# A change to a kernel

A Trainium2 kernel in raw Bass. Each change is traced through the code before it is run; then its result is given, and at the end why.

## The inputs

From the reference program:

~~~python
kernel_name = 'mk_adj_preln_d1_adj_r2_369c6d'
~~~

The reference program's inputs, by name, type and shape:

~~~text
x: float32 [64, 128, 128]
adj: float32 [64, 128, 128]
L0_gnn_w_se: float32 [3, 128]
L0_gnn_b_se: float32 [3]
L0_gnn_conv1_w: float32 [128, 128, 1]
L0_gnn_bn1_g: float32 [128]
L0_gnn_bn1_b: float32 [128]
L0_gnn_bn1_m: float32 [128]
L0_gnn_bn1_v: float32 [128]
L0_gnn_conv2_w: float32 [128, 128, 17]
L0_gnn_bn2_g: float32 [128]
L0_gnn_bn2_b: float32 [128]
L0_gnn_bn2_m: float32 [128]
L0_gnn_bn2_v: float32 [128]
L0_gnn_w_msg: float32 [128, 128]
L0_gnn_b_msg: float32 [128]
L0_gnn_w_ih: float32 [384, 256]
L0_gnn_b_ih: float32 [384]
L0_gnn_w_hh: float32 [384, 128]
L0_gnn_b_hh: float32 [384]
~~~

## The kernel

This version passes the check below. Parts that the changes do not touch are left out, as marked.

~~~python
from contextlib import ExitStack
import concourse.bass as bass
from concourse import mybir
F32 = mybir.dt.float32
F32R = mybir.dt.float32r
ALU = mybir.AluOpType
ACT = mybir.ActivationFunctionType
P = 128
NB = 64
GB = 8
NG = NB // GB
GW = GB * P
NCH = 2
# ... lines 14 to 16 left out
HALF, QUART = P // 2, P // 4
# ... lines 18 to 26 left out
R, Z, N = 0, 1, 2
def IH(gate, part):
    return NT + 1 + 2 * gate + part
def HH(gate):
    return NT + 7 + gate
NBLK = NT + 10
# ... lines 33 to 37 left out
MW = P + 4
# ... lines 39 to 43 left out
def gnn_kernel(nc, x_first, x_nm, x_t, adj_t, w_in, w_conv, w_gate, par_in, row_in, bias_in, ln_rows, slot_rows, out):
    ctx = ExitStack()
    with ctx:
        def sb(name, shape, dt=F32):
            return ctx.enter_context(nc.sbuf_tensor(name, shape, dt))
        def sem(name):
            return ctx.enter_context(nc.semaphore(name))
# ... lines 51 to 59 left out
        wt_hi = sb("wt_hi", [P, NBLK, P], F32R)
        wt_lo = sb("wt_lo", [P, NBLK, P], F32R)
        w_a = sb("w_a", [P, P + MW])
        xin = sb("xin", [P, GB, P])
        stats = sb("stats", [P, GB, 6])
# ... lines 65 to 83 left out
        xc_hi = sb("xc_hi", [P, GW], F32R)
        xc_lo = sb("xc_lo", [P, GW], F32R)
# ... lines 86 to 89 left out
        turned = sb("turned", [P, GB, SLOT], F32R)
        rows = sb("rows", [P, 4, P], F32R)
        msg = sb("msg", [P, GB, P])
        mask = sb("mask", [P, GB, P])
        aff = sb("aff", [P, GB, P])
        n_hi = sb("n_hi", [P, P, GB], F32R)
        n_lo = sb("n_lo", [P, P, GB], F32R)
        xts = [sb(f"xt{i}", [P, GW]) for i in range(3)]
        hn = xts[2][:].rearrange("p (j c) -> p j c", c=P)
        gn = [sb(f"gn{c}", [P, CW]) for c in range(NCH)]
        gate = sb("gate", [P, 8, CW])
        gr, gz, gd, ob = ([gate[:, 2 * i + c, :] for c in range(NCH)] for i in range(4))
        early = gate[:].rearrange("p k n -> p (k n)")
        w2 = sb("w2", [P, TAPS, P])
        col_ln = w2[:, 0:2 * GB, :].rearrange("p (k j) c -> p k (j c)", k=2)
        wg = early[:, 0:9 * P].rearrange("p (k c) -> p k c", c=P)
        fb = early[:, 9 * P:17 * P].rearrange("p (k c) -> p k c", c=P)
        fbb = early[:, 17 * P:21 * P].rearrange("p (k c) -> p k c", c=P)
        fab = early[:, 21 * P:29 * P].rearrange("p (k r c) -> p k r c", r=2, c=P)
        ps = ctx.enter_context(nc.psum_tensor("ps", [P, 8, CW], F32))
        x_landed, xh_landed, wa_landed, w2a_landed, w2b_landed, wg_landed, par_landed, row_landed, bias_landed, mask_landed = (
            sem("x_landed"), sem("xh_landed"), sem("wa_landed"), sem("w2a_landed"), sem("w2b_landed"),
            sem("wg_landed"), sem("par_landed"), sem("row_landed"), sem("bias_landed"), sem("mask_landed"))
        xt_landed = [sem(f"xt_landed{i}") for i in range(3)]
        rows_stored, col_landed = sem("rows_stored"), sem("col_landed")
        out_stored = [sem(f"out_stored{c}") for c in range(NCH)]
        pair_landed = [sem(f"pair_landed{r}") for r in range(2)]
        pair_summed = [sem(f"pair_summed{r}") for r in range(2)]
        out_filled = sem("out_filled")
        out_added = [sem(f"out_added{c}") for c in range(NCH)]
        idle_set = sem("idle_set")
        pool_set, ident_ready, pool_par, par_ready, row_ready, pads_set = (
            sem("pool_set"), sem("ident_ready"), sem("pool_par"), sem("par_ready"), sem("row_ready"),
            sem("pads_set"))
        row_split, sums_ready, wt_hi_ready, wt_lo_ready = (
            sem("row_split"), sem("sums_ready"), sem("wt_hi_ready"), sem("wt_lo_ready"))
        stats_ready, mv_ready, vpe_ready, scale_ready, rstd_ready, hn_ready, centred, h_hi_ready = (
            sem("stats_ready"), sem("mv_ready"), sem("vpe_ready"), sem("scale_ready"), sem("rstd_ready"),
            sem("hn_ready"), sem("centred"), sem("h_hi_ready"))
        half_stats, mv_first, vpe_first, rstd_first, hn_first, h_hi_first = (
            sem("half_stats"), sem("mv_first"), sem("vpe_first"), sem("rstd_first"), sem("hn_first"), sem("h_hi_first"))
        ht_ps, hf_ready, hg_ready, h_lo_ready = (
            sem("ht_ps"), sem("hf_ready"), sem("hg_ready"), sem("h_lo_ready"))
        conv1_ps, c_ready, u_ready, vtb_ready, vtu_ready = (
            sem("conv1_ps"), sem("c_ready"), sem("u_ready"), sem("vtb_ready"), sem("vtu_ready"))
        v_hib_ready, v_hiu_ready, v_lob_ready, v_lou_ready = (
            sem("v_hib_ready"), sem("v_hiu_ready"), sem("v_lob_ready"), sem("v_lou_ready"))
        conv2_ps, mbs_ready, mb_ready, y_ready, xc_hi_ready, xc_lo_ready = (
            sem("conv2_ps"), sem("mbs_ready"), sem("mb_ready"), sem("y_ready"), sem("xc_hi_ready"),
            sem("xc_lo_ready"))
        msg_ps, raw_ready, s_ready, msg_ready, s_steps, slots_ready, rows_ps, rows_ready = (
            sem("msg_ps"), sem("raw_ready"), sem("s_ready"), sem("msg_ready"), sem("s_steps"), sem("slots_ready"), sem("rows_ps"),
            sem("rows_ready"))
        turned_ready, turned_stored, rows_landed = sem("turned_ready"), sem("turned_stored"), sem("rows_landed")
        zeros_set = sem("zeros_set")
        slot_hi, slot_lo, slot_sq = sem("slot_hi"), sem("slot_lo"), sem("slot_sq")
        dist_ps, e_ready, a_ready, nmp_ps, n_hi_ready, n_lo_ready = (
            sem("dist_ps"), sem("e_ready"), sem("a_ready"), sem("nmp_ps"), sem("n_hi_ready"), sem("n_lo_ready"))
        half_set, held_ready, stay_ready, kept_ready = (
            sem("half_set"), sem("held_ready"), sem("stay_ready"), sem("kept_ready"))
        ghn_ps, r_ps, gin_ps, z_ps, ghn_ready, r_ready, z_ready = (
            sem("ghn_ps"), sem("r_ps"), sem("gin_ps"), sem("z_ps"), sem("ghn_ready"), sem("r_ready"),
            sem("z_ready"))
        rg_ready, v_ready, cand_ready, diff_ready, zd_ready, out_ready = (
            sem("rg_ready"), sem("v_ready"), sem("cand_ready"), sem("diff_ready"),
            sem("zd_ready"), sem("out_ready"))
# ... lines 156 to 159 left out
        def bank(i):
            return ps[:, i, :]
        def cols(c):
            return slice(c * CW, (c + 1) * CW)
        LAST = NCH * (NG - 1) + 1
        PART_BANKS = ((3, 4, 5, 6), (3, 4, 5, 6), (0, 1, 2, 7))
        PART_COLS = (slice(0, CW), slice(CW, CW + QW), slice(CW + QW, GW))
# ... lines 167 to 172 left out
        def stored(k, n=1):
            return wt_hi[:, k:k + n, :], wt_lo[:, k:k + n, :]
# ... lines 175 to 178 left out
        LOTS = [
# ... lines 180 to 191 left out
            (wg[:, 0:6, :], IH(0, 0), 6),
# ... lines 193 to 195 left out
        def distances(engine, g):
# ... lines 197 to 216 left out
            hi = left[:, :, 0:6].rearrange("p b (r k) -> p b r k", k=3)
            lo = left[:, :, 6:12].rearrange("p b (r k) -> p b r k", k=3)
            engine.wait_ge(s_steps, base + 5)
            engine.tensor_scalar(sq[:], sq[:], -0.5, None, ALU.mult).then_inc(s_steps, 1)
            engine.tensor_copy(halves[:, :, :, 0, :], hi.bitcast(F32)).then_inc(s_steps, 1)
            engine.wait_ge(s_steps, base + 7)
            engine.tensor_copy(left[:, :, 12], sq[:]).then_inc(s_steps, 1)
            engine.tensor_copy(halves[:, :, :, 1, :], lo.bitcast(F32)).then_inc(s_steps, 1)
# ... lines 225 to 230 left out
        def _(sp):
            sp.dma_start(xin[:, 0:4, :], x_first[0, :, 0:4, :]).then_inc(xh_landed, 16)
            sp.dma_start(xin[:, 4:8, :], x_first[0, :, 4:8, :]).then_inc(x_landed, 16)
            sp.dma_start(w_a[:], w_in).then_inc(wa_landed, 16)
            sp.dma_start(w2[:, 0:8, :], w_conv[:, 0:8, :]).then_inc(w2a_landed, 16)
            sp.dma_start(w2[:, 8:TAPS, :], w_conv[:, 8:TAPS, :]).then_inc(w2b_landed, 16)
            for r in range(2):
                sp.dma_start(fab[:, :, r, :], pairs[:, :, r, :]).then_inc(pair_landed[r], 16)
            sp.dma_start(wg, w_gate).then_inc(wg_landed, 16)
            sp.dma_start(bias[:], bias_in).then_inc(bias_landed, 16)
            sp.dma_start(mask[:], adj_t[0]).then_inc(mask_landed, 16)
# ... lines 242 to 252 left out
                sp.wait_ge(turned_ready, done + 1)
                upto(sp, rows_landed, 80 * done)
                for i in range(4):
                    ns = slice(32 * i, 32 * i + 32)
                    sp.dma_start(slot_rows.rearrange("(i s) q n -> s q i n", s=SLOT)[:, :, :, ns],
                                 turned[ns].bitcast(F32).rearrange("s (q i) n -> s q i n", q=2)).then_inc(turned_stored, 16)
                sp.wait_ge(turned_stored, 64 * (done + 1))
                sp.wait_ge(dist_ps, g)
                sp.wait_ge(zeros_set, 1)
                for i in range(4):
                    first = SLOT * i
                    sp.dma_start(right_rows[first:first + KD, :, i * P:(i + 1) * P].bitcast(F32),
                                 slot_rows[first + KD:first + 2 * KD]).then_inc(rows_landed, 16)
                sp.dma_start(rows[:, 0:4:2, :].bitcast(F32), slot_rows).then_inc(rows_landed, 16)
            sp.wait_ge(hn_ready, NCH)
            sp.wait_ge(hn_first, 2)
            sp.dma_start(xin[:], x_first[1]).then_inc(x_landed, 16)
# ... lines 270 to 280 stand in the diff
            for g in range(1, NG):
                if g > BY_TRANSPOSE:
                    factor_loads(g)
                if g + 2 < NG:
                    if g > 2:
                        sp.wait_ge(hf_ready, NCH * g)
                    sp.dma_start(xts[(g + 2) % 3][:], x_t[g + 2]).then_inc(xt_landed[(g + 2) % 3], 16)
                if g + 1 < NG:
                    sp.wait_ge(a_ready, NCH * (g + 1))
                    sp.dma_start(mask[:], adj_t[g + 1]).then_inc(mask_landed, 16)
                    sp.dma_start(out[g], x_t[g]).then_inc(out_filled, 16)
                if g + 3 < NG:
                    sp.wait_ge(stats_ready, g + 3)
                    sp.dma_start(xin[:], x_nm[g + 1]).then_inc(x_landed, 16)
                if g + 2 < NG:
                    column_rows(g + 2)
            for p in range(3):
                sp.wait_ge(out_ready, LAST + p)
                sp.dma_start(out[NG - 1, :, PART_COLS[p]], part_of(ob, p)).then_inc(out_stored[min(p, 1)], 16)
            sp.wait_ge(out_stored[0], 16)
            sp.wait_ge(out_stored[1], 16 * 2)
            sp.wait_ge(out_added[0], 16 * (NG - 1))
            sp.wait_ge(out_added[1], 16 * (NG - 1))
        @block.gpsimd
        def _(pool):
# ... lines 306 to 321 left out
            def ln_scale_first(step):
                tiles = (slice(0, 4), slice(4, GB), slice(0, GB))[step]
# ... lines 324 to 327 left out
                pool.tensor_tensor(rstd[:, tiles], vpe[:, tiles], neg_half[:, tiles], ALU.pow).then_inc(rstd_first, 1)
# ... lines 329 to 334 left out
            def affine_power():
                pool.wait_ge(par_landed, 16)
# ... lines 337 to 357 left out
            pool.wait_ge(row_landed, 32)
# ... lines 359 to 368 left out
            for g in range(1, NG):
                if g + 1 < NG:
# ... lines 371 to 374 left out
                for c in range(NCH):
                    pool.wait_ge(out_ready, NCH * (g - 1) + c + 1)
                    pool.dma_start(out[g - 1, :, cols(c)], ob[c], accum_op=ALU.add).then_inc(out_added[c], 16)
        @block.scalar
        def _(act):
            act.dma_start(par[:, 0:NPAR], par_in).then_inc(par_landed, 16)
            act.dma_start(row_raw[0:1, :], row_in).then_inc(row_landed, 16)
            act.dma_start(row_raw[32:33, :], row_in).then_inc(row_landed, 16)
            def lot_high(n):
                source, first, count = LOTS[n]
                if n == 0:
                    act.wait_ge(wa_landed, 16)
                elif n == 1:
                    act.wait_ge(w2b_landed, 16)
# ... lines 389 to 392 left out
                elif n == 6:
                    act.wait_ge(w2a_landed, 16)
                elif n == 8:
                    act.wait_ge(pair_summed[1], 16)
                elif n == 11:
                    act.wait_ge(wg_landed, 16)
                act.activation(wt_hi[:, first:first + count, :], source, ACT.Copy).then_inc(wt_hi_ready, 1)
            def ln_rows_first(g, tiles):
                act.wait_ge(rstd_ready, g + 1)
                upto(act, ht_ps, NCH * g)
                for j in tiles:
                    last = act.activation(hn[:, j, :], xin[:, j, :], ACT.Identity, bias=nmr[:, j:j + 1],
                                          scale=rstd[:, j:j + 1])
                if j == GB - 1:
                    last.then_inc(hn_ready, NCH)
            def h_rows_first():
                for c, src in ((0, 6), (1, 7)):
                    act.wait_ge(ht_ps, c + 1)
                    act.activation(h_hi[0][:, cols(c)], bank(src), ACT.Relu).then_inc(h_hi_first, 1)
            def hf_rows_first():
                for c, src in ((0, 6), (1, 7)):
                    act.wait_ge(h_lo_ready, c + 1)
                    act.activation(hf[0][:, cols(c)], bank(src), ACT.Relu).then_inc(hf_ready, 1)
            def by_graphs(g, c, src):
                upto(act, msg_ps, g)
                act.activation(hg[:, :, c * HALF:(c + 1) * HALF], bank(src).rearrange("p (n b) -> p b n", b=GB),
                               ACT.Relu).then_inc(hg_ready, 1)
            def h_high(g, c):
                act.wait_ge(hf_ready, NCH * g + c + 1)
                upto(act, z_ps, NCH * (g - 2) + c + 1)
                act.activation(h_hi[g % 2][:, cols(c)], hf[g % 2][:, cols(c)], ACT.Copy).then_inc(h_hi_ready, 1)
            def graphs_of(g, c):
                act.wait_ge(msg_ps, g)
                act.activation(hg[:, :, c * HALF:(c + 1) * HALF],
                               hf[g % 2][:, cols(c)].rearrange("p (n b) -> p b n", b=GB),
                               ACT.Copy).then_inc(hg_ready, 1)
            def h_rows(g, c, src):
                act.wait_ge(ht_ps, NCH * g + c + 1)
                upto(act, diff_ready, NCH * (g - 2) + c + 1)
                upto(act, z_ps, NCH * (g - 2) + c + 1)
                act.activation(h_hi[g % 2][:, cols(c)], bank(src), ACT.Relu)
                act.activation(hf[g % 2][:, cols(c)], bank(src), ACT.Relu).then_inc(hf_ready, 1)
            def conv1_rows(g, c, src):
# ... lines 436 to 439 left out
                act.activation(cp[:, 4 + c * HALF:4 + (c + 1) * HALF, :],
                               bank(src).rearrange("p (n b) -> p n b", b=GB), ACT.Relu,
# ... lines 442 to 451 left out
            def v_high_u(g, part):
                hi = v_hi[:, 3:9].rearrange("p (u v) l b -> p u v l b", v=3)
                if part == 0:
                    act.wait_ge(u_ready, g + 1)
                    upto(act, conv2_ps, 9 * g)
                    act.activation(hi[:, :, 0, 1:1 + VN, :], u[:, :, every(1, VN), :],
# ... lines 458 to 460 left out
                for i in range(2):
                    act.activation(hi[:, i, 1:3, 1:1 + VN, :], vtu[:, i], ACT.Copy).then_inc(v_hiu_ready, 1)
# ... lines 463 to 471 left out
            def messages(g, first=0):
# ... lines 473 to 480 left out
                upto(act, nmp_ps, NCH * g)
# ... lines 482 to 487 left out
            def slots_first(step):
                left, right = slots[:, 0], slots[:, 1]
                halves = right[:, :, 0:12].rearrange("p b (r h k) -> p b r h k", r=2, h=2)
                hi = left[:, :, 0:6].rearrange("p b (r k) -> p b r k", k=3)
                lo = left[:, :, 6:12].rearrange("p b (r k) -> p b r k", k=3)
                if step == 0:
                    act.wait_ge(s_ready, 2)
                    act.wait_ge(pool_set, 5)
                    act.activation(hi, s_sb[:, :, 0:3].unsqueeze(2).broadcast_to([P, GB, 2, 3]),
                                   ACT.Copy).then_inc(slot_hi, 1)
                elif step == 1:
                    act.wait_ge(slot_hi, 1)
                    act.activation(halves[:, :, :, 0, :], hi.bitcast(F32), ACT.Copy)
                    act.wait_ge(slot_sq, 3)
                    act.activation(left[:, :, 12], sq[:], ACT.Copy).then_inc(slot_hi, 1)
                    act.wait_ge(slot_lo, 1)
                    act.activation(halves[:, :, :, 1, :], lo.bitcast(F32), ACT.Copy)
                else:
                    act.wait_ge(slot_lo, 2)
                    act.activation(right[:, :, 14:16], left[:, :, 12:14].bitcast(F32), ACT.Copy).then_inc(slots_ready, 1)
            def factor_rows(g):
                act.wait_ge(rows_ps, g + 1)
                upto(act, dist_ps, g)
                act.activation(rows[:], bank(7).rearrange("p (k n) -> p k n", n=P), ACT.Copy).then_inc(rows_ready, 1)
# ... lines 512 to 517 stand in the diff
                                       ACT.Exp, scale=2.0).then_inc(e_ready, 1)
                    return
                act.activation(aff[:].rearrange("p (q i) n -> p i q n", i=4),
                               ps[:, 3:7, 0:2 * P].rearrange("p i (q n) -> p i q n", n=P), ACT.Exp,
                               scale=2.0).then_inc(e_ready, 2)
            def n_high(g, c, src):
                act.wait_ge(nmp_ps, NCH * g + c + 1)
                upto(act, z_ps, NCH * g)
                act.activation(n_hi[:, :, 4 * c:4 * c + 4], bank(src).rearrange("p (b n) -> p n b", n=P),
                               ACT.Copy).then_inc(n_hi_ready, 1)
            def xc_high(g):
                act.wait_ge(y_ready, 7 * g + 7)
                for c in range(NCH):
                    act.activation(xc_hi[:, cols(c)], y[:, cols(c)], ACT.Relu).then_inc(xc_hi_ready, 1)
            def ghn_rows(g, c):
                act.wait_ge(ghn_ps, NCH * g + c + 1)
                upto(act, out_ready, NCH * (g - 1) + c + 1)
                act.activation(gn[c][:], bank(3), ACT.Identity, bias=par[:, HN:HN + 1],
                               scale=0.5).then_inc(ghn_ready, 1)
            def reset_rows(g, c):
                act.wait_ge(r_ps, NCH * g + c + 1)
                upto(act, rg_ready, NCH * (g - 1) + c + 1)
                act.activation(gr[c], bank(4), ACT.Tanh, bias=par[:, HR:HR + 1], scale=0.5).then_inc(r_ready, 1)
            def update_rows(g, c):
                act.wait_ge(z_ps, NCH * g + c + 1)
                upto(act, zd_ready, NCH * (g - 1) + c + 1)
                act.activation(gz[c], bank(6), ACT.Tanh, bias=par[:, HZ:HZ + 1], scale=0.5).then_inc(z_ready, 1)
# ... lines 545 to 549 left out
            def part_reset(p):
                act.wait_ge(r_ps, LAST + p)
                act.activation(part_of(gr, p), part_bank(p, 1), ACT.Tanh, bias=par[:, HR:HR + 1],
                               scale=0.5).then_inc(r_ready, 1)
            def part_update(p):
                act.wait_ge(z_ps, LAST + p)
# ... lines 556 to 568 left out
            act.wait_ge(row_landed, 32)
# ... lines 570 to 627 left out
            for g in range(1, NG):
                ahead = g + 1 < NG
# ... lines 630 to 673 left out
                    v_high_u(g + 1, 0)
                    v_high_u(g + 1, 1)
                    reset_rows(g, 1)
                    raw_messages(g + 1)
            act.wait_ge(half_set, 1)
            part_reset(0)
            part_update(0)
            part_ghn(1)
            part_candidate(0)
            part_ghn(2)
            part_update(1)
            part_update(2)
            part_reset(1)
            part_reset(2)
            part_candidate(1)
            part_candidate(2)
# ... lines 690 to 696 stand in the diff
                dve.wait_ge(hn_first, 3)
                upto(dve, vpe_ready, 2 * (g - 2))
                for j in range(GB):
                    last = dve.bn_aggr(mv[:, j, :], stats[:, j, :])
                last.then_inc(mv_ready, 1)
                dve.wait_ge(mv_ready, g - 1)
                dve.wait_ge(rstd_first, 3)
                upto(dve, scale_ready, g - 2)
                dve.tensor_scalar(vpe[:], mv[:, :, 1], EPS, None, ALU.add).then_inc(vpe_ready, 1)
                upto(dve, rows_stored, 16 * (g - 2))
                dve.tensor_copy(scale[:, 0, :], mv[:, :, 0]).then_inc(vpe_ready, 1)
            def ln_apply(g, c):
                dve.wait_ge(col_landed, 16 * (g - 1))
                dve.wait_ge(xt_landed[g % 3], 16 * ((g - 2) // 3 + 1))
                dve.wait_ge(diff_ready, NCH * (g - 2) + c + 1)
                dst = hf[g % 2][:, cols(c)]
                dve.tensor_tensor(dst, xts[g % 3][:, cols(c)], col_ln[:, 0, cols(c)],
                                  ALU.subtract).then_inc(centred, 1)
# ... lines 715 to 725 stand in the diff
                dve.tensor_tensor(wt_lo[:, first:first + count, :], source, wt_hi[:, first:first + count, :],
                                  ALU.subtract).then_inc(wt_lo_ready, 1)
            def h_low(g, c):
                if g == 1:
                    dve.wait_ge(hf_ready, NCH * g + c + 1)
                else:
                    dve.wait_ge(h_hi_ready, NCH * (g - 2) + c + 1)
                upto(dve, z_ps, NCH * (g - 2) + c + 1)
                dve.tensor_tensor(h_lo[g % 2][:, cols(c)], hf[g % 2][:, cols(c)], h_hi[g % 2][:, cols(c)],
                                  ALU.subtract).then_inc(h_lo_ready, 1)
            def some_moments(tiles):
                for j in range(tiles.start, tiles.stop):
                    last = dve.bn_aggr(mv[:, j, :], stats[:, j, :])
                last.then_inc(mv_first, 1)
            def ln_first(step, tiles):
                dve.wait_ge(mv_first, step + 1)
                dve.tensor_scalar(vpe[:, tiles], mv[:, tiles, 1], EPS, None, ALU.add).then_inc(vpe_first, 1)
            def offset(tiles):
                dve.scalar_tensor_tensor(out=nmr[:, tiles], in0=mv[:, tiles, 0], scalar=-1.0, in1=rstd[:, tiles],
                                         op0=ALU.mult, op1=ALU.mult).then_inc(rstd_ready, 1)
            def hn_rows_first(tiles):
                for j in range(tiles.start, tiles.stop):
                    last = dve.tensor_scalar(hn[:, j, :], xin[:, j, :], mv[:, j, 0:1], rstd[:, j:j + 1],
                                             ALU.subtract, ALU.mult)
                last.then_inc(hn_first, 1)
            def h_low_first(c, src):
                dve.wait_ge(h_hi_first, c + 1)
                dve.scalar_tensor_tensor(out=h_lo[0][:, cols(c)], in0=bank(src), scalar=0.0,
                                         in1=h_hi[0][:, cols(c)], op0=ALU.max,
# ... lines 755 to 782 left out
            def v_low_u(g, part):
                hi = v_hi[:, 3:9].rearrange("p (u v) l b -> p u v l b", v=3)
                lo = v_lo[:, 3:9].rearrange("p (u v) l b -> p u v l b", v=3)
                dve.wait_ge(v_hiu_ready, 3 * g + 1 + part)
                if part == 0:
                    dve.tensor_tensor(lo[:, :, 0, 1:1 + VN, :], u[:, :, every(1, VN), :], hi[:, :, 0, 1:1 + VN, :],
                                      ALU.subtract).then_inc(v_lou_ready, 1)
                else:
                    i = part - 1
                    dve.tensor_tensor(lo[:, i, 1:3, 1:1 + VN, :], vtu[:, i], hi[:, i, 1:3, 1:1 + VN, :],
# ... lines 793 to 801 left out
            def add_h(g):
                dve.wait_ge(mb_ready, 2 * g + 2)
                upto(dve, xc_lo_ready, NCH * g)
                upto(dve, xc_hi_ready, NCH * g)
# ... lines 806 to 823 left out
            def xc_low(g, c):
                dve.wait_ge(xc_hi_ready, NCH * g + c + 1)
                upto(dve, z_ps, NCH * (g - 1) + c + 1)
                dve.scalar_tensor_tensor(out=xc_lo[:, cols(c)], in0=y[:, cols(c)], scalar=0.0, in1=xc_hi[:, cols(c)],
                                         op0=ALU.max, op1=ALU.subtract).then_inc(xc_lo_ready, 1)
            def raw_messages(g):
                dve.wait_ge(msg_ps, g + 1)
                dve.wait_ge(bias_landed, 16)
# ... lines 832 to 839 left out
                dve.wait_ge(nmp_ps, NCH * g)
# ... lines 841 to 846 left out
            def masked(g, c):
                dve.wait_ge(e_ready, 2 * g + c + 1)
                dve.wait_ge(mask_landed, 16 * (g + 1))
                bs = slice(4 * c, 4 * c + 4)
                dve.tensor_tensor(aff[:, bs, :], aff[:, bs, :], mask[:, bs, :], ALU.mult).then_inc(a_ready, 1)
            def n_low(g, c, src):
                dve.wait_ge(n_hi_ready, NCH * g + c + 1)
                upto(dve, z_ps, NCH * g)
                bs = slice(4 * c, 4 * c + 4)
                dve.tensor_tensor(n_lo[:, :, bs], bank(src).rearrange("p (b n) -> p n b", n=P), n_hi[:, :, bs],
                                  ALU.subtract).then_inc(n_lo_ready, 1)
            def reset(g, c):
# ... lines 859 to 863 left out
                dve.wait_ge(gin_ps, NCH * g + c + 1)
                dve.tensor_tensor(gn[c][:], bank(5), gn[c][:], ALU.add).then_inc(v_ready, 1)
# ... lines 866 to 870 left out
                              slots[:, :, :, 0:KD].bitcast(F32).rearrange("p k b s -> p b k s")).then_inc(turned_ready, 1)
            def slots_low_first(step):
                left = slots[:, 0]
                s = s_sb[:, :, 0:3]
                if step == 0:
                    dve.wait_ge(s_ready, 2)
                    dve.scalar_tensor_tensor(out=ssq[:], in0=s, scalar=-0.5, in1=s, op0=ALU.mult,
                                             op1=ALU.mult).then_inc(slot_sq, 1)
                    dve.wait_ge(slot_hi, 1)
                    dve.tensor_tensor(left[:, :, 6:12].rearrange("p b (r k) -> p b r k", k=3),
                                      s.unsqueeze(2).broadcast_to([P, GB, 2, 3]),
                                      left[:, :, 0:6].rearrange("p b (r k) -> p b r k", k=3),
                                      ALU.subtract).then_inc(slot_lo, 1)
                    dve.wait_ge(slot_sq, 1)
                    dve.tensor_tensor(sq[:], ssq[:, :, 0], ssq[:, :, 1], ALU.add).then_inc(slot_sq, 1)
                    dve.wait_ge(slot_sq, 2)
                    dve.tensor_tensor(sq[:], sq[:], ssq[:, :, 2], ALU.add).then_inc(slot_sq, 1)
# ... lines 888 to 904 stand in the diff
                dve.scalar_tensor_tensor(out=part_of(gn, p), in0=part_of(gr, p), scalar=1.0, in1=part_of(gn, p),
                                         op0=ALU.add, op1=ALU.mult).then_inc(rg_ready, 1)
            def part_sum(p):
                dve.wait_ge(rg_ready, LAST + p)
                dve.wait_ge(gin_ps, LAST + p)
                dve.tensor_tensor(part_of(gn, p), part_bank(p, 2), part_of(gn, p), ALU.add).then_inc(v_ready, 1)
            def part_hold(p):
                dve.wait_ge(z_ready, LAST + p)
                dve.scalar_tensor_tensor(out=part_of(gd, p), in0=part_of(gz, p), scalar=1.0,
                                         in1=hf[1][:, PART_COLS[p]], op0=ALU.add, op1=ALU.mult).then_inc(zd_ready, 1)
            def part_hold_x(p):
                dve.wait_ge(xt_landed[(NG - 1) % 3], 16 * ((NG - 3) // 3 + 1))
                dve.wait_ge(zd_ready, LAST + p)
                dve.scalar_tensor_tensor(out=part_of(gd, p), in0=part_of(gd, p), scalar=0.5,
                                         in1=xts[(NG - 1) % 3][:, PART_COLS[p]], op0=ALU.mult, op1=ALU.add).then_inc(held_ready, 1)
            def part_keep(p):
# ... lines 921 to 924 left out
            def part_out(p):
                dve.wait_ge(kept_ready, p + 1)
                dve.wait_ge(held_ready, p + 1)
                dve.wait_ge(out_added[min(p, 1)], 16 * (NG - 1))
# ... lines 929 to 935 left out
            dve.wait_ge(xh_landed, 16)
            for j in range(4):
                last = stats_of(0, j)
            last.then_inc(half_stats, 1)
# ... lines 940 to 942 left out
            dve.wait_ge(x_landed, 16)
            for j in range(4, GB):
                last = stats_of(0, j)
            last.then_inc(stats_ready, 1)
            dve.wait_ge(stats_ready, 1)
# ... lines 948 to 955 left out
            dve.wait_ge(w2a_landed, 16)
# ... lines 957 to 959 left out
            dve.wait_ge(w2b_landed, 16)
# ... lines 961 to 978 left out
            lot_low(6)
            level2_u(0)
            lot_low(7)
            v_low_u(0, 1)
            join_b(0, 1)
            slots_low_first(0)
            v_low_u(0, 2)
            slots_low_first(1)
            lot_low(8)
            add_h(0)
            add_shared(0, 0)
            join_y(0, 0, 0)
            lot_low(9)
            join_y(0, 0, 1)
            lot_low(10)
            masked(0, 0)
# ... lines 995 to 1021 stand in the diff
            level1(1)
            v_low_b(1, 0)
            v_low_b(1, 1)
            level2_u(1)
            for part in range(3):
                v_low_u(1, part)
            reset(0, 1)
            for g in range(1, NG):
                ahead = g + 1 < NG
                if g == 1:
                    join_b(g, 0)
                    join_b(g, 1)
                    add_h(g)
                    update(g - 1, 1)
                else:
                    turn(g)
                    update(g - 1, 1)
# ... lines 1039 to 1057 left out
                if g <= BY_TRANSPOSE:
# ... lines 1059 to 1064 left out
                    if g + 2 < NG:
                        ln_stats(g + 2)
                else:
# ... lines 1068 to 1074 left out
                    if g + 2 < NG:
                        ln_stats(g + 2)
# ... lines 1077 to 1081 left out
                if g + 2 < NG:
# ... lines 1083 to 1089 left out
                if ahead:
                    reset(g, 0)
                    level2_u(g + 1)
                    update(g, 0)
# ... lines 1094 to 1116 left out
        def _(pe):
            def three(dst, blk, hi, lo, start, stop):
                pe.matmul(dst, wt_hi[:, blk, :], hi, start=start, stop=False)
                pe.matmul(dst, wt_hi[:, blk, :], lo, start=False, stop=False)
                return pe.matmul(dst, wt_lo[:, blk, :], hi, start=False, stop=stop)
            def h_transpose(g, c, dst):
# ... lines 1123 to 1135 left out
                for j in range(4):
                    last = pe.transpose(ps[:, dst, j * P:(j + 1) * P], hn[:, 4 * c + j, :], ident[:])
                last.then_inc(ht_ps, 1)
            def conv1(g, c, dst):
# ... lines 1140 to 1145 left out
                elif dst == 1:
# ... lines 1147 to 1149 left out
                three(bank(dst), CONV1, h_hi[g % 2][:, cols(c)], h_lo[g % 2][:, cols(c)], True,
                      True).then_inc(conv1_ps, 1)
            def conv1_first(c, dst):
                h, low = h_hi[0][:, cols(c)], h_lo[0][:, cols(c)]
                pe.wait_ge(h_hi_first, c + 1)
                pe.wait_ge(wt_hi_ready, 1)
                pe.matmul(bank(dst), wt_hi[:, CONV1, :], h, start=True, stop=False)
                pe.wait_ge(wt_lo_ready, 1)
                pe.matmul(bank(dst), wt_lo[:, CONV1, :], h, start=False, stop=False)
                pe.wait_ge(h_lo_ready, c + 1)
                pe.matmul(bank(dst), wt_hi[:, CONV1, :], low, start=False, stop=True).then_inc(conv1_ps, 1)
# ... lines 1161 to 1164 left out
            def messages(g, first=0):
# ... lines 1166 to 1171 left out
                for k, count in enumerate(COUNTS):
                    for i in range(count):
                        last = pe.matmul(ps[:, first + k, i * MW:(i + 1) * MW], hg[:, 3 * k + i, :], w_a[:, P:P + MW],
                                         start=not biased, stop=not biased or i == count - 1)
                last.then_inc(msg_ps, 1)
            def factor_transposes(g):
                pe.wait_ge(slots_ready, g + 1)
                pe.wait_ge(c_ready, NCH * g + NCH)
                for k in range(4):
                    side, q = k % 2, k // 2
                    src = slots[:, side, 4 * q:4 * q + 4, :].rearrange("p b s -> p (b s)").bitcast(F32)
                    last = pe.transpose(ps[:, 7, k * P:(k + 1) * P], src, ident[:])
                last.then_inc(rows_ps, 1)
            def distance(g):
                if g > BY_TRANSPOSE:
# ... lines 1187 to 1189 left out
                    for q in range(2):
                        last = pe.matmul(bank(5 + 2 * q), rows[:, 2 * q, :], right_rows[:, q, :], start=True, stop=True)
                    last.then_inc(dist_ps, 1)
# ... lines 1193 to 1198 left out
                for q in range(2):
                    for i in range(4):
                        rs = slice(SLOT * i, SLOT * i + KD)
                        last = pe.matmul(ps[:, 3 + i, q * P:(q + 1) * P], rows[rs, 2 * q, :], rows[rs, 2 * q + 1, :],
                                         start=True, stop=True)
                last.then_inc(dist_ps, 1)
            def gather(g, c, dst):
# ... lines 1206 to 1208 left out
                for i in range(4):
                    b = 4 * c + i
                    last = pe.matmul(ps[:, dst, i * P:(i + 1) * P], msg[:, b, :], aff[:, b, :], start=True, stop=True)
                last.then_inc(nmp_ps, 1)
            def sub_conv_first(q):
                i, v = q // 3, q % 3
                dst = quarter(v)
# ... lines 1216 to 1229 left out
                for k, blk in enumerate(taps):
                    pe.matmul(dst, wt_hi[:, blk, :], v_hi[:, q, k:k + QUART, :], start=k == 0, stop=False)
# ... lines 1232 to 1235 left out
                for k, blk in enumerate(taps):
                    pe.matmul(dst, wt_hi[:, blk, :], v_lo[:, q, k:k + QUART, :], start=False, stop=False)
                pe.wait_ge(wt_lo_ready, LOT_OF_SUB[q])
                for k, blk in enumerate(taps):
                    last = pe.matmul(dst, wt_lo[:, blk, :], v_hi[:, q, k:k + QUART, :], start=False,
                                     stop=k == len(taps) - 1)
                last.then_inc(conv2_ps, 1)
            def sub_conv(g, q):
# ... lines 1244 to 1261 left out
                dst = quarter(v)
                taps = SUBS[q]
                for k, blk in enumerate(taps):
                    last = three(dst, blk, v_hi[:, q, k:k + QUART, :], v_lo[:, q, k:k + QUART, :], k == 0,
                                 k == len(taps) - 1)
                last.then_inc(conv2_ps, 1)
            def gates_h(g, c, ahead):
                h = (h_hi[g % 2][:, cols(c)], h_lo[g % 2][:, cols(c)])
# ... lines 1270 to 1279 left out
                three(bank(3), HH(N), *h, True, True).then_inc(ghn_ps, 1)
                if c:
                    pe.wait_ge(r_ready, NCH * g + 1)
                three(bank(4), HH(R), *h, True, False)
                if c:
                    pe.wait_ge(z_ready, NCH * g + 1)
                three(bank(6), HH(Z), *h, True, False)
            def n_last(g, c):
                return c == 0 and g > BY_TRANSPOSE
            def gates_n(g, c):
                last = n_last(g, c)
                nm = [n[:, c * HALF:(c + 1) * HALF, :] for n in (n_hi, n_lo)]
                if c == 0:
                    pe.wait_ge(n_lo_ready, NCH * g + NCH)
                    if g == 0:
                        pe.wait_ge(wt_lo_ready, LOT_OF_GATES)
                if last:
                    three(bank(4), IH(R, 1), *nm, False, True).then_inc(r_ps, 1)
                    three(bank(5), IH(N, 1), *nm, False, True).then_inc(gin_ps, 1)
                    three(bank(6), IH(Z, 1), *nm, False, True).then_inc(z_ps, 1)
                    return
                three(bank(4), IH(R, 1), *nm, False, False)
                if c:
# ... lines 1303 to 1324 stand in the diff
                    pe.wait_ge(ghn_ready, LAST)
                else:
                    pe.wait_ge(mbs_ready, 3 * NG)
                    pe.wait_ge(y_ready, 7 * NG)
                    pe.wait_ge(n_lo_ready, NCH * NG)
                three(part_bank(p, 0), HH(N), *h, True, True).then_inc(ghn_ps, 1)
            def part_inputs(p):
                first = HALF + (p - 1) * QUART
                nm = [n[:, first:first + QUART, :] for n in (n_hi, n_lo)]
                xc = (xc_hi[:, PART_COLS[p]], xc_lo[:, PART_COLS[p]])
                return nm, xc
            def part_gate(p, gate_no, dst, done):
                h = (h_hi[1][:, PART_COLS[p]], h_lo[1][:, PART_COLS[p]])
                nm, xc = part_inputs(p)
                if p == 1:
                    pe.wait_ge(z_ready if gate_no == Z else r_ready, LAST)
                three(part_bank(p, dst), HH(gate_no), *h, True, False)
                three(part_bank(p, dst), IH(gate_no, 1), *nm, False, False)
                pe.wait_ge(xc_lo_ready, NCH * NG)
                three(part_bank(p, dst), IH(gate_no, 0), *xc, False, True).then_inc(done, 1)
            def part_n(p):
                nm, xc = part_inputs(p)
                if p == 1:
                    pe.wait_ge(v_ready, LAST)
                three(part_bank(p, 2), IH(N, 1), *nm, True, False)
                three(part_bank(p, 2), IH(N, 0), *xc, False, True).then_inc(gin_ps, 1)
            def keep_busy(count):
                for _ in range(count):
                    pe.matmul(bank(1), idle[:, 0:P], idle[:], start=True, stop=True)
# ... lines 1354 to 1361 left out
            pe.wait_ge(row_split, 3)
            pe.wait_ge(row_ready, 4)
            message_biases(3)
            keep_busy(2)
            sub_conv_first(0)
            sub_conv_first(1)
            sub_conv_first(2)
            messages(0, 3)
            sub_conv_first(3)
            sub_conv_first(4)
            sub_conv_first(5)
            factor_transposes(0)
            sub_conv_first(6)
            distance(0)
            sub_conv_first(7)
            sub_conv_first(8)
            gather(0, 0, 5)
# ... lines 1379 to 1393 stand in the diff
                sub_conv(g, 1)
                sub_conv(g, 2)
                if g <= BY_TRANSPOSE:
                    factor_transposes(g)
                sub_conv(g, 3)
                if g <= BY_TRANSPOSE:
                    distance(g)
                sub_conv(g, 4)
                sub_conv(g, 5)
                if g <= BY_TRANSPOSE:
                    gather(g, 0, 5)
                sub_conv(g, 6)
                if g <= BY_TRANSPOSE:
                    gather(g, 1, 7)
                sub_conv(g, 7)
                if g > BY_TRANSPOSE:
                    distance(g)
# ... lines 1411 to 1418 left out
                if g <= BY_TRANSPOSE:
                    gates_n(g, 0)
                    gates_xc(g, 0)
                else:
                    gates_xc(g, 0)
                    gates_n(g, 0)
                if ahead:
# ... lines 1426 to 1428 left out
                    gates_xc(g, 1)
                else:
                    for p in (1, 2):
                        part_n_of_h(p)
                    for p in (1, 2):
                        part_gate(p, Z, 3, z_ps)
                    for p in (1, 2):
                        part_gate(p, R, 1, r_ps)
# ... lines 1437 to 1441 left out
def kernel(**inputs):
# ... lines 1443 to 1447 left out
    x = np.asarray(inputs["x"]).reshape(NG, GB, P, P)
    adj = np.asarray(inputs["adj"]).reshape(NG, GB, P, P)
    arrays = {}
    arrays["x_first"] = x[:2].reshape(2, GB, GB, 16, P).transpose(0, 3, 1, 2, 4).reshape(2, P, GB, P)
    arrays["x_nm"] = x[2:].transpose(0, 2, 1, 3)
    arrays["x_t"] = x.transpose(0, 3, 2, 1).reshape(NG, P, GW)
# ... lines 1454 to 1471 left out
    out = nc.dram_tensor("out", (NG, P, GW), F32, kind="ExternalOutput").ap()
# ... lines 1473 to 1476 left out
    return np.ascontiguousarray(got.reshape(NG, P, P, GB).transpose(0, 3, 2, 1)).reshape(NB, P, P)
~~~

## The check

Each version is built for the chip and then run in the instruction-level simulator with its race detector on. The run must end, and the outputs must be finite and agree with the reference within bounds. A version can fail by a data race, a semaphore race, a deadlock, NaN or inf, wrong values, a read of memory that it has not written, or a refusal by the build. The simulator fills memory that was never written with NaN and refuses most reads of bytes that still belong to an earlier tile.

## Change 1, to the kernel above

~~~diff
--- before.py
+++ after.py
@@ -270,11 +270,12 @@
             sp.wait_ge(a_ready, NCH)
             sp.dma_start(mask[:], adj_t[1]).then_inc(mask_landed, 16)
             sp.dma_start(out[0], x_t[0]).then_inc(out_filled, 16)
+            sp.wait_ge(nmp_ps, NCH)
+            sp.dma_start(aff[:], x_nm[0]).then_inc(x_landed, 16)
+            sp.wait_ge(ht_ps, 2 * NCH)
+            sp.dma_start(xts[2][:], x_t[2]).then_inc(xt_landed[2], 16)
             sp.wait_ge(hn_ready, 2 * NCH)
             sp.wait_ge(hn_first, 3)
-            sp.dma_start(xin[:], x_nm[0]).then_inc(x_landed, 16)
-            sp.wait_ge(ht_ps, 2 * NCH)
-            sp.dma_start(xts[2][:], x_t[2]).then_inc(xt_landed[2], 16)
             sp.wait_ge(stats_ready, 3)
             sp.dma_start(xin[:], x_nm[1]).then_inc(x_landed, 16)
             column_rows(2)
@@ -512,6 +513,8 @@
             def exponent(g):
                 act.wait_ge(dist_ps, g + 1)
                 upto(act, nmp_ps, NCH * g)
+                if g == 1:
+                    act.wait_ge(stats_ready, 3)
                 if g > BY_TRANSPOSE:
                     for q in range(2):
                         act.activation(aff[:, 4 * q:4 * q + 4, :], bank(5 + 2 * q).rearrange("p (i n) -> p i n", n=P),
@@ -690,7 +693,7 @@
         @block.vector
         def _(dve):
             def stats_of(g, j):
-                return dve.bn_stats(stats[:, j, :], xin[:, j, :])
+                return dve.bn_stats(stats[:, j, :], (aff if g == 2 else xin)[:, j, :])
             def moments(g):
                 dve.wait_ge(stats_ready, g + 1)
                 dve.wait_ge(hn_ready, 2 * NCH)
@@ -715,11 +718,12 @@
                 dve.wait_ge(centred, NCH * (g - 2) + c + 1)
                 dve.scalar_tensor_tensor(out=dst, in0=dst, scalar=0.0, in1=col_ln[:, 1, cols(c)], op0=ALU.max,
                                          op1=ALU.mult).then_inc(hf_ready, 1)
-            def ln_stats(g):
+            def ln_stats(g, tiles=range(GB)):
                 dve.wait_ge(x_landed, 16 * (g + 1))
-                for j in range(GB):
+                for j in tiles:
                     last = stats_of(g, j)
-                last.then_inc(stats_ready, 1)
+                if j == GB - 1:
+                    last.then_inc(stats_ready, 1)
             def lot_low(n):
                 source, first, count = LOTS[n]
                 dve.wait_ge(wt_hi_ready, n + 1)
@@ -888,17 +892,21 @@
                     return
                 dve.wait_ge(slot_hi, 2)
                 dve.tensor_tensor(left[:, :, 13], sq[:], left[:, :, 12], ALU.subtract).then_inc(slot_lo, 1)
-            def update(g, c):
+            def change(g, c):
                 dve.wait_ge(cand_ready, NCH * g + c + 1)
                 dve.tensor_tensor(gd[c], hf[g % 2][:, cols(c)], gn[c][:], ALU.subtract).then_inc(diff_ready, 1)
                 dve.wait_ge(z_ready, NCH * g + c + 1)
                 dve.wait_ge(diff_ready, NCH * g + c + 1)
                 dve.scalar_tensor_tensor(out=gd[c], in0=gz[c], scalar=1.0, in1=gd[c], op0=ALU.add,
                                          op1=ALU.mult).then_inc(zd_ready, 1)
+            def put_out(g, c):
                 dve.wait_ge(zd_ready, NCH * g + c + 1)
                 upto(dve, out_added[c], 16 * g)
                 dve.scalar_tensor_tensor(out=ob[c], in0=gd[c], scalar=0.5, in1=gn[c][:], op0=ALU.mult,
                                          op1=ALU.add).then_inc(out_ready, 1)
+            def update(g, c):
+                change(g, c)
+                put_out(g, c)
             def part_scaled(p):
                 dve.wait_ge(r_ready, LAST + p)
                 dve.wait_ge(ghn_ready, LAST + p)
@@ -995,27 +1003,30 @@
             masked(0, 1)
             lot_low(11)
             add_shared(0, 1)
-            ln_stats(1)
             lot_low(12)
+            ln_stats(1, range(0, 4))
             n_low(0, 0, 5)
             n_low(0, 1, 7)
             join_y(0, 1, 0)
             join_y(0, 1, 1)
+            ln_stats(1, range(4, GB))
             dve.wait_ge(stats_ready, 2)
             dve.wait_ge(hn_ready, NCH)
             some_moments(slice(0, GB))
             ln_first(2, slice(0, GB))
             xc_low(0, 0)
             xc_low(0, 1)
+            ln_stats(2, range(0, 4))
             dve.wait_ge(rstd_first, 3)
             offset(slice(4, GB))
             dve.wait_ge(ht_ps, NCH)
             hn_rows_first(slice(0, 4))
             reset(0, 0)
-            update(0, 0)
+            ln_stats(2, range(4, GB))
+            change(0, 0)
             h_low(1, 0)
             h_low(1, 1)
-            ln_stats(2)
+            put_out(0, 0)
             moments(2)
             level2_b(1, 0)
             level2_b(1, 1)
@@ -1303,22 +1314,38 @@
                     pe.wait_ge(v_ready, NCH * g + 1)
                 three(bank(5), IH(N, 1), *nm, True, False)
                 three(bank(6), IH(Z, 1), *nm, False, False)
+            def gates_xc_first():
+                hi, lo = xc_hi[:, cols(0)], xc_lo[:, cols(0)]
+                pe.wait_ge(xc_hi_ready, 1)
+                for gate_no, dst in ((R, 4), (N, 5)):
+                    pe.matmul(bank(dst), wt_hi[:, IH(gate_no, 0), :], hi, start=False, stop=False)
+                    pe.matmul(bank(dst), wt_lo[:, IH(gate_no, 0), :], hi, start=False, stop=False)
+                pe.wait_ge(xc_lo_ready, 1)
+                pe.matmul(bank(4), wt_hi[:, IH(R, 0), :], lo, start=False, stop=True).then_inc(r_ps, 1)
+                pe.matmul(bank(5), wt_hi[:, IH(N, 0), :], lo, start=False, stop=True).then_inc(gin_ps, 1)
+                three(bank(6), IH(Z, 0), hi, lo, False, True).then_inc(z_ps, 1)
+            def xc_reset(g, c):
+                pe.wait_ge(xc_lo_ready, NCH * g + c + 1)
+                three(bank(4), IH(R, 0), xc_hi[:, cols(c)], xc_lo[:, cols(c)], False, True).then_inc(r_ps, 1)
+            def xc_rest(g, c):
+                xc = (xc_hi[:, cols(c)], xc_lo[:, cols(c)])
+                if g < NG - 1:
+                    three(bank(5), IH(N, 0), *xc, False, True).then_inc(gin_ps, 1)
+                    three(bank(6), IH(Z, 0), *xc, False, True).then_inc(z_ps, 1)
+                else:
+                    three(bank(6), IH(Z, 0), *xc, False, True).then_inc(z_ps, 1)
+                    three(bank(5), IH(N, 0), *xc, False, True).then_inc(gin_ps, 1)
             def gates_xc(g, c):
-                xc = (xc_hi[:, cols(c)], xc_lo[:, cols(c)])
-                pe.wait_ge(xc_lo_ready, NCH * g + c + 1)
                 if n_last(g, c):
+                    xc = (xc_hi[:, cols(c)], xc_lo[:, cols(c)])
+                    pe.wait_ge(xc_lo_ready, NCH * g + c + 1)
                     three(bank(4), IH(R, 0), *xc, False, False)
                     pe.wait_ge(n_lo_ready, NCH * g + 1)
                     three(bank(5), IH(N, 0), *xc, True, False)
                     three(bank(6), IH(Z, 0), *xc, False, False)
                     return
-                three(bank(4), IH(R, 0), *xc, False, True).then_inc(r_ps, 1)
-                if g < NG - 1:
-                    three(bank(5), IH(N, 0), *xc, False, True).then_inc(gin_ps, 1)
-                    three(bank(6), IH(Z, 0), *xc, False, True).then_inc(z_ps, 1)
-                else:
-                    three(bank(6), IH(Z, 0), *xc, False, True).then_inc(z_ps, 1)
-                    three(bank(5), IH(N, 0), *xc, False, True).then_inc(gin_ps, 1)
+                xc_reset(g, c)
+                xc_rest(g, c)
             def part_n_of_h(p):
                 h = (h_hi[1][:, PART_COLS[p]], h_lo[1][:, PART_COLS[p]])
                 if p == 1:
@@ -1379,15 +1406,16 @@
             gather(0, 1, 7)
             gates_h(0, 0, True)
             gates_n(0, 0)
-            gates_xc(0, 0)
+            gates_xc_first()
             gates_h(0, 1, True)
             h_transpose(1, 0, 0)
             h_transpose(1, 1, 1)
             gates_n(0, 1)
             conv1(1, 0, 2)
             conv1(1, 1, 7)
+            xc_reset(0, 1)
             messages(1)
-            gates_xc(0, 1)
+            xc_rest(0, 1)
             for g in range(1, NG):
                 ahead = g + 1 < NG
                 sub_conv(g, 0)
~~~

### Trace

**Step 1. The hunks.**
- Hunk 1 (SP): `x_nm[0]` now lands in `aff` behind `nmp_ps >= 2`. The `xts[2]` load follows it. The waits on `hn_ready` and `hn_first` now stand before the `x_nm[1]` load into `xin`. Touches `x_landed`, `xt_landed[2]`.
- Hunk 2 (ACT): `exponent(1)` also waits `stats_ready >= 3`.
- Hunk 3 (DVE): `stats_of(2, j)` reads `aff`.
- Hunk 4: `ln_stats` takes a tile range and increments `stats_ready` only at j = 7.
- Hunk 5: `update` is split into `change` and `put_out`.
- Hunk 6: `ln_stats(1)` and `ln_stats(2)` are halved. `ln_stats(2)` moves earlier. `h_low(1, ·)` now sits between `change(0, 0)` and `put_out(0, 0)`.
- Hunk 7 (PE): new `gates_xc_first`, `xc_reset`, `xc_rest` on banks 4, 5, 6.
- Hunk 8: `messages(1)` now sits between `xc_reset(0, 1)` and `xc_rest(0, 1)`.

**Step 2. The load into `aff`.** `aff` and `xin` are both `[P, GB, P]` fp32, so the shape fits. Is group 0 done with `aff`? `gather(0, 0, 5)` and `gather(0, 1, 7)` read it and raise `nmp_ps` to 2. The Trainium skill (TensorE: Matmul & The Clock Gate) states that matmuls start and end in program order, so the increment on the last one covers all eight. The DVE writes in `masked(0, c)` are covered by `sp.wait_ge(a_ready, NCH)`, and they follow `e_ready`. The next writer, `exponent(1)`, waits `stats_ready >= 3`, posted at j = 7 of `ln_stats(2, range(4, GB))`. `masked(1, c)` then follows `e_ready`. Both sides are closed.

**Step 3. Counts on `x_landed`.**
- 16: `xin[:, 4:8]`
- 32: `x_first[1]`
- 48: `aff`
- 64: `x_nm[1]`

`ln_stats(g)` waits `16 * (g + 1)`: 32 for g = 1, 48 for g = 2, 64 for g = 3, 128 for g = 7. The totals are unchanged. The 64 load follows `stats_ready >= 3`, which follows DVE's wait for 48, so loads three and four never overlap.

**Step 4. Can loads two and three be in flight together?** The Trainium skill (DMA: Bandwidth & Descriptors) warns that two DMAs in flight on one semaphore can meet a wait with the later DMA's partial increments. Before the change, the third load stood behind `hn_first >= 3`. That is posted by `hn_rows_first(slice(0, 4))`, after DVE's `x_landed >= 32` wait. Those waits now come after the load. The printed waits before it are `a_ready >= 2` and `nmp_ps >= 2`.

`a_ready` reaches 2 at `masked(0, 1)`. DVE order is `masked(0, 1)`, `lot_low(11)`, `add_shared(0, 1)`, `lot_low(12)`, and then `ln_stats(1, range(0, 4))` with the wait for 32. So `a_ready >= 2` precedes that wait and does not imply it.

`nmp_ps` reaches 2 at `gather(0, 1, 7)`. Its waits (lines 1206 to 1208) are left out. DVE's reader of bank 7 after it, `n_low(0, 1, 7)`, comes later. `gather(0, 0, 5)` comes before `n_low(0, 0, 5)`, which is itself after the wait for 32 but depends on gather, not the reverse. Of the DVE instructions after the 32 wait in this stretch, `n_low` is downstream of gather and feeds `gates_n`, and `join_y(0, 1, ·)` feeds `gates_xc`. No printed chain leads from the 32 wait to `nmp_ps >= 2`.

SP has no printed `wait_ge(x_landed, 32)`. So nothing printed orders the third DMA's increments after `dve.wait_ge(x_landed, 32)` or after completion of `x_first[1]`. With `x_landed` at 16 and both DMAs outstanding, 32 can be made of increments from both. This is a wait that different increments can meet. In time `x_first[1]` is issued long before, but no semaphore says it has landed. The suspicion stands.

**Step 5. `xts[2]`, which is `hn`.** The load waits `ht_ps >= 4`, posted by `h_transpose(1, 1, 1)`, the last reader of `hn` for group 1. It lost the preceding waits on `hn_ready >= 4` and `hn_first >= 3`. The transposes read the tiles those writers produce; their waits (1123 to 1135) are left out and untouched. The transposes must follow the writers, so `ht_ps >= 4` carries that order on.

The `x_nm[1]` load into `xin` keeps `hn_ready`, `hn_first` and `stats_ready >= 3`, covering every reader of group 1's `xin`.

**Step 6. `stats` overwritten earlier.** `ln_stats(2, range(0, 4))` writes `stats[:, 0:4]`, last read by `some_moments(slice(0, GB))`. Between them `ln_first(2, …)` waits `mv_first >= 3`, which that `some_moments` posts. `ln_stats(1, range(0, 4))` follows group 0's moments by the earlier `mv_first` waits. `mv` is rewritten only in `moments(2)`, which did not move ahead of `hn_rows_first`.

**Step 7. Deadlock?** DVE blocks at `x_landed >= 48`. That needs `a_ready >= 2` and `nmp_ps >= 2`, both earlier than `n_low(0, 1, 7)`, which DVE has passed. SP's earlier waits, `hn_ready >= 2` and `hn_first >= 2`, belong to group 0. Then SP waits `ht_ps >= 4`, which needs `hn_rows_first`, reachable once 48 arrives. `exponent(1)` needs `stats_ready >= 3`, which needs only `reset(0, 0)` to pass. `h_low(1, c)` waits `hf_ready >= 3, 4` from ACT's `h_rows(1, c)`. ACT's order (570 to 627) is left out, so whether a wait on `out_ready >= 1` stands before `h_rows(1, ·)` cannot be read. No printed cycle exists.

**Step 8. `gates_xc_first`.** It waits `xc_hi_ready >= 1` before reading `hi` and `xc_lo_ready >= 1` before reading `lo`. `wt_lo` is covered by `wt_lo_ready >= LOT_OF_GATES` in `gates_n(0, 0)`. Banks 4 and 5 each receive hi·hi, lo·hi and hi·lo, the same three terms as `three`, all with `start=False` onto groups opened by `gates_h` and `gates_n`. `r_ps`, `gin_ps` and `z_ps` each go to 1. The sums and counts match.

**Step 9. `messages(1)` inside the group.** With `first=0` it writes banks from 0 upward. `COUNTS` is left out; index `3 * k + i` over 8 graphs gives three banks, 0 to 2. The open groups are in 5 and 6, and ACT reads bank 4 after `r_ps >= 2`. The banks are disjoint, and on PE the move puts one new wait ahead of `messages(1)`, `xc_lo_ready >= 2`, which DVE posts early.

**Step 10. `change` and `put_out`.** `put_out(0, 0)` still waits `zd_ready >= 1`. `h_low(1, c)` touches `h_lo[1]`, `hf[1]` and `h_hi[1]`, none of them `gd`, `gn` or `ob`, so the interleaving is harmless.

**Step 11. Weighing.** The data paths close. The printed fault is step 4: the `aff` load increments `x_landed` with no order to DVE's wait for 32 or to the completion of `x_first[1]`. It is met before the possible hang of step 7, which depends on lines left out. The forecast is a semaphore race on `x_landed`. A pass would need a chain in the omitted lines that implies `x_landed >= 32` before `nmp_ps >= 2`.

Verdict before the run: it fails with a semaphore race (chance of passing: 25 in 100).

### Result

The version failed with a semaphore race.

~~~text
SemaphoreRace: SP (I-69) increments semaphore 100:x_landed from 32 to 48 and is not ordered after DVE (I-1273)'s wait for it >= 32, which can be met by SP (I-64) (incremented it to 32) and also by this update: on hardware the wait may pass after either.
~~~

## Trying a fix

Step 4 found it: I-64 is the `x_first[1]` load, I-69 the `aff` load, and I-1273 DVE's wait for 32. A repair can order I-69 after that wait or the increments it counts. An SP wait for 32 does this and keeps the early load.

~~~diff
--- before.py
+++ after.py
@@ -272,4 +272,5 @@
             sp.dma_start(out[0], x_t[0]).then_inc(out_filled, 16)
             sp.wait_ge(nmp_ps, NCH)
+            sp.wait_ge(x_landed, 32)
             sp.dma_start(aff[:], x_nm[0]).then_inc(x_landed, 16)
             sp.wait_ge(ht_ps, 2 * NCH)
~~~

The third load now starts only after both counted increments have completed, so DVE's wait for 32 cannot use its increments. No cycle arises: SP issued both loads earlier, and their completion needs nothing later. The load to 64 still follows `stats_ready >= 3`. The remaining risk is a second fault behind this one, in the shortened waits before `xts[2]` or in ACT's left-out order around `exponent(1)`; it weighs little. Chance of passing: 87 in 100.

The patched version passed the check.

The run confirms that `sp.wait_ge(x_landed, 32)` ends the semaphore race and that no second fault stood behind it; the patched version was not run on a chip. The patch cures the fault, and the early load into `aff` stays. It gives up any overlap of that load with `x_first[1]`, and SP's later loads queue behind the same wait. The shortened waits before `xts[2]` passed only as part of the whole change.

## Why change 1 failed

In the passing kernel `sp.wait_ge(hn_first, 3)` held the third load back until DVE had passed its wait for 32.

The rule: a DMA's increment that a `wait_ge` did not count must be ordered after that wait, or after the increments that it counted. The Trainium skill (DMA: Bandwidth & Descriptors) gives the reason, as step 4 says.

A chip could be harmed if `x_first[1]` landed late: `bn_stats` would read stale `xin` (not run).

The trace in hindsight. Step 4 decided it. Its doubt about a chain in the omitted waits of `gather` is settled: the message finds none.

Left-out lines carried step 5 (waits of `h_transpose`), step 6 (group 0's `mv_first` waits), step 7 (ACT's order) and step 9 (`COUNTS`, banks 0 to 2 inferred). The possible hang of step 7 did not occur in the patched version, which adds one SP wait, otherwise keeps that instruction order, and ran to its end in the simulator.

To carry over. When a load moves to another buffer and ahead of the waits that guarded the old one, but keeps its completion semaphore, check that a wait before it still follows the consumer's wait for the previous count, or the increments which that wait counts. Waits that free the new destination need not give that order.
